# A change to a kernel

A Trainium2 kernel in Tile for eight cores. Each change is traced through the code before it is run; then its result is given, and at the end why.

## The inputs

From the reference program:

~~~python
kernel_name = 'mk_flamingo_gated_d1_seqx_r4_c63e45'
~~~

The reference program's inputs, by name, type and shape, before any split over the cores:

~~~text
x: bfloat16 [64, 128, 256]
ctx_1024: bfloat16 [64, 128, 256]
g_xattn: bfloat16 [1]
g_ffn: bfloat16 [1]
L0_xattn_Wq: bfloat16 [16, 256, 16]
L0_xattn_Wk: bfloat16 [16, 256, 16]
L0_xattn_Wv: bfloat16 [16, 256, 16]
L0_xattn_Wo: bfloat16 [256, 256]
L0_xattn_bo: bfloat16 [256]
L0_ffn_w1_w: bfloat16 [1024, 256]
L0_ffn_w1_s: bfloat16 [1024]
L0_ffn_w2_w: bfloat16 [1024, 256]
L0_ffn_w2_s: bfloat16 [1024]
L0_ffn_h1_w: bfloat16 [1024, 1024]
L0_ffn_h1_s: bfloat16 [1024]
L0_ffn_h2_w: bfloat16 [1024, 1024]
L0_ffn_h2_s: bfloat16 [1024]
L0_ffn_w3_w: bfloat16 [256, 1024]
L0_ffn_w3_s: bfloat16 [256]
~~~

## The kernel

This version passes the check below. Lines that stand in the diff are not repeated here, as marked.

~~~python
import concourse.bass as bass
# ... lines 2 to 7 stand in the diff
ALU = mybir.AluOpType
AX = mybir.AxisListType
NB = 8
P = 128
# ... lines 12 to 17 stand in the diff
def kernel(tc, ins, outs):
    nc = tc.nc
    x, ctx = ins["x"], ins["ctx_1024"]
    out = outs[0]
    from contextlib import ExitStack
    with ExitStack() as es:
        es.enter_context(nc.allow_low_precision("bf16 operands"))
        es.enter_context(nc.allow_non_contiguous_dma("weight layouts"))
        cst = es.enter_context(tc.tile_pool(name="cst", bufs=1))
# ... lines 27 to 34 stand in the diff
        wkk = cst.tile([P, 2, 16, 16], BF, name="wkk")
        wv = cst.tile([P, 2, 16, 16], BF, name="wv")
        woT = cst.tile([P, 2, E], BF, name="woT")
        w1T = cst.tile([P, 2, HID], BF, name="w1T")
        w2T = cst.tile([P, 2, HID], BF, name="w2T")
        h1T = cst.tile([P, 8, HID], BF, name="h1T")
# ... lines 41 to 262 stand in the diff
                cc.wait_inc(cc.sems[b], inc, acquire=[every[:, b]])
        for b in range(NB):
            nc.sync.dma_start(out=ov[b], in_=every[:, b])
~~~

## The check

Each version is built for the chip and then run in the instruction-level simulator with its race detector on. The run must end, and the outputs must be finite and agree with the reference within bounds. A version can fail by a data race, a semaphore race, a deadlock, NaN or inf, wrong values, a read of memory that it has not written, or a refusal by the build. The simulator fills memory that was never written with NaN and refuses most reads of bytes that still belong to an earlier tile. Tile gives a tile its slot at its first write; tiles of one tag take their slots in the order in which the code first writes them, while other ready work may be reordered; a deadlock over slots is found when the kernel is built.

## Change 1, to the kernel above

~~~diff
--- before.py
+++ after.py
@@ -2,6 +2,7 @@
 import concourse.tile as tile
 from concourse import mybir
 from concourse.masks import make_identity
+import numpy as np
 BF = mybir.dt.bfloat16
 F32 = mybir.dt.float32
 ACT = mybir.ActivationFunctionType
@@ -12,6 +13,90 @@
 E = 256
 HID = 1024
 G = 2
+N = G * P
+NG = NB // G
+class Plan:
+    LAT = 0.18
+    def __init__(self):
+        self.ops, self.writers, self.users, self.ready = [], {}, {}, {}
+        self.bufs, self.tag_of = {}, {}
+    def tile(self, key, tag, bufs):
+        self.tag_of[key] = tag
+        self.bufs[tag] = bufs
+    def op(self, engs, due, reads, writes, table=None, lag=None, after=()):
+        i = len(self.ops)
+        deps = {}
+        for k in reads:
+            if k in self.ready:
+                deps[("t", k)] = self.ready[k]
+            for w in self.writers.get(k, ()):
+                deps[w] = max(deps.get(w, -9.0), -(lag or {}).get(k, 0.0))
+            self.users.setdefault(k, []).append(i)
+        for w in after:
+            deps[w] = max(deps.get(w, -9.0), 0.0)
+        for k in writes:
+            self.writers.setdefault(k, []).append(i)
+            self.users.setdefault(k, []).append(i)
+        alloc = [k for k in writes if k in self.tag_of and len(self.writers[k]) == 1]
+        self.ops.append(dict(engs=engs, due=due, deps=deps, table=table, alloc=alloc, i=i))
+        return i
+    def run(self):
+        n = len(self.ops)
+        free, table = {}, [None]
+        fin, eng_of, left, order = {}, {}, set(range(n)), []
+        seq = {}
+        def start(o):
+            t = 0.0
+            for d, lag in o["deps"].items():
+                if isinstance(d, tuple):
+                    t = max(t, lag)
+                    continue
+                if d not in fin:
+                    return None
+                t = max(t, fin[d] + lag, 0.0)
+            for k in o["alloc"]:
+                tag = self.tag_of[k]
+                s = seq.setdefault(tag, [])
+                if len(s) >= self.bufs[tag]:
+                    for u in self.users[s[-self.bufs[tag]]]:
+                        if u not in fin:
+                            return None
+                        t = max(t, fin[u] + self.LAT)
+            return t
+        while left:
+            best = None
+            cand = {}
+            for i in left:
+                o = self.ops[i]
+                t = start(o)
+                if t is None:
+                    continue
+                for e, (cost, _) in o["engs"].items():
+                    lat = 0.0
+                    for d in o["deps"]:
+                        if not isinstance(d, tuple) and d in eng_of and eng_of[d] != e:
+                            lat = self.LAT
+                    sw = o["table"] is not None and table[0] is not None and o["table"] != table[0]
+                    cand.setdefault(e, []).append((max(t + lat, free.get(e, 0.0)), o["due"] + (8.0 if sw else 0.0), i, cost + (1.3 if sw else 0.0)))
+            for e, cs in cand.items():
+                t0 = min(c[0] for c in cs)
+                c = min((c for c in cs if c[0] <= t0 + 0.12), key=lambda c: (c[1], c[2]))
+                if best is None or (c[0], c[1]) < best[0]:
+                    best = ((c[0], c[1]), e, c)
+            assert best is not None, "no piece can go next"
+            _, e, (t, _, i, cost) = best
+            o = self.ops[i]
+            if o["table"] is not None:
+                table[0] = o["table"]
+            for k in o["alloc"]:
+                seq.setdefault(self.tag_of[k], []).append(k)
+            fin[i] = t + cost
+            free[e] = t + cost
+            eng_of[i] = e
+            left.discard(i)
+            order.append((t, len(order), e, i))
+        order.sort()
+        return order, fin
 def input_shard_spec():
     s = (("core_a", "core_b", "hbm"), None, None)
     return {"x": s, "ctx_1024": s}
@@ -27,8 +112,7 @@
         wk = es.enter_context(tc.tile_pool(name="wk", bufs=2))
         fb = es.enter_context(tc.tile_pool(name="fb", bufs=2))
         psS = es.enter_context(tc.tile_pool(name="psS", bufs=1, space=bass.MemoryType.PSUM))
-        psF = es.enter_context(tc.tile_pool(name="psF", bufs=2, space=bass.MemoryType.PSUM))
-        psM = es.enter_context(tc.tile_pool(name="psM", bufs=2, space=bass.MemoryType.PSUM))
+        psA = es.enter_context(tc.tile_pool(name="psA", bufs=4, space=bass.MemoryType.PSUM))
         xs = cst.tile([P, NB, E], BF, name="xs")
         ctxT = cst.tile([P, 2, NB * P], BF, name="ctxT")
         wq = cst.tile([P, 2, 16, 16], BF, name="wq")
@@ -41,222 +125,333 @@
         h2T = cst.tile([P, 8, HID], BF, name="h2T")
         w3T = cst.tile([P, 8, E], BF, name="w3T")
         ctxf = ctx.rearrange("b s e -> (b s) e")
-        nc.scalar.dma_start(out=xs[:, 0, :], in_=x[0])
-        nc.sync.dma_start_transpose(out=ctxT[:, :, 0:P], in_=ctxf[0:P, :])
-        for c in range(2):
-            nc.scalar.dma_start(out=wq[:, c], in_=ins["L0_xattn_Wq"][:, c * P:(c + 1) * P, :].rearrange("h p d -> p h d"))
-            nc.gpsimd.dma_start(out=wkk[:, c], in_=ins["L0_xattn_Wk"][:, c * P:(c + 1) * P, :].rearrange("h p d -> p h d"))
-        for c in range(2):
-            nc.scalar.dma_start(out=wv[:, c], in_=ins["L0_xattn_Wv"][:, c * P:(c + 1) * P, :].rearrange("h p d -> p h d"))
-        nc.scalar.dma_start(out=xs[:, 1:NB, :], in_=x[1:NB].rearrange("b s e -> s b e"))
-        nc.sync.dma_start_transpose(out=woT[:, :, :], in_=ins["L0_xattn_Wo"][:, :])
-        nc.sync.dma_start_transpose(out=ctxT[:, :, P:2 * P], in_=ctxf[P:2 * P, :])
-        nc.sync.dma_start_transpose(out=w1T[:, :, :], in_=ins["L0_ffn_w1_w"][:, :])
-        nc.sync.dma_start_transpose(out=w2T[:, :, :], in_=ins["L0_ffn_w2_w"][:, :])
-        nc.sync.dma_start_transpose(out=ctxT[:, :, 2 * P:], in_=ctxf[2 * P:, :])
-        for c in range(4):
-            nc.sync.dma_start_transpose(out=h1T[:, :, c * 256:(c + 1) * 256], in_=ins["L0_ffn_h1_w"][c * 256:(c + 1) * 256, :])
-        for c in range(4):
-            nc.sync.dma_start_transpose(out=h2T[:, :, c * 256:(c + 1) * 256], in_=ins["L0_ffn_h2_w"][c * 256:(c + 1) * 256, :])
-        nc.sync.dma_start_transpose(out=w3T[:, :, :], in_=ins["L0_ffn_w3_w"][:, :])
-        ident = cst.tile([P, P], BF, name="ident")
-        make_identity(nc, ident[:])
-        ones_c = cst.tile([P, 16], BF, name="ones_c")
-        nc.gpsimd.memset(ones_c[:], 1.0)
-        parm = cst.tile([P, 2], F32, name="parm")
-        nc.gpsimd.memset(parm[:, 0:1], 1.0)
-        nc.gpsimd.memset(parm[:, 1:2], 0.0)
-        for i in range(1, 8):
-            for par in range(2):
-                nc.gpsimd.affine_select(out=parm[:, par:par + 1], in_=parm[:, par:par + 1], compare_op=ALU.is_gt,
-                                        fill=float((i % 2) == par), base=16 * i, pattern=[[0, 1]], channel_multiplier=-1)
-        onehot = cst.tile([P, 4, P], BF, name="onehot")
-        nc.gpsimd.memset(onehot[:], 0.0)
-        for r in range(4):
-            nc.gpsimd.affine_select(out=onehot[:], in_=onehot[:], compare_op=ALU.not_equal, fill=-1.0,
-                                    base=-36 * r, pattern=[[-1, 4], [0, P]], channel_multiplier=1)
-        negh = cst.tile([P, NB], F32, name="negh")
-        nc.gpsimd.memset(negh[:], -0.5)
-        vaug, mrep = [], []
-        for i in range(2):
-            v = cst.tile([P, 16, 17], BF, name=f"vaug{i}")
-            nc.gpsimd.memset(v[:, :, 16:17], 1.0)
-            vaug.append(v)
-            m = cst.tile([P, 4, 32], BF, name=f"mrep{i}")
-            nc.gpsimd.memset(m[:], 0.0)
-            mrep.append(m)
-        sraw = cst.tile([32, P], BF, name="sraw")
-        for i, n in enumerate(("w1", "w2", "h1", "h2")):
-            nc.gpsimd.dma_start(out=sraw[8 * i:8 * i + 8, :], in_=ins[f"L0_ffn_{n}_s"].rearrange("(t p) -> t p", p=P))
-        scl = cst.tile([P, 32], F32, name="scl")
-        ps = psM.tile([P, 32], BF, name="ps_scl", tag="m")
-        nc.tensor.transpose(ps[:], sraw[:], ident[0:32, 0:32])
-        nc.vector.tensor_copy(scl[:], ps[:])
+        rows = np.arange(P)
+        tab = np.zeros((P, 8), np.float32)
+        tab[:, 0] = (rows // 16) % 2 == 0
+        tab[:, 1] = (rows // 16) % 2 == 1
+        for k in range(4):
+            tab[:, 2 + k] = -1.0 * (rows % 32 == 4 * (rows // 32) + k)
+        tabd = nc.inline_tensor(tab)
+        tabs = cst.tile([P, 8], F32, name="tabs")
         def bcast(ap, n):
             return ap.rearrange("(o n) -> o n", o=1).broadcast_to([P, n])
         gx = cst.tile([P, 1], BF, name="gx")
         gf = cst.tile([P, 1], BF, name="gf")
         bo_b = cst.tile([P, E], BF, name="bo_b")
         s3_b = cst.tile([P, E], BF, name="s3_b")
-        nc.gpsimd.dma_start(out=gx[:], in_=bcast(ins["g_xattn"], 1))
-        nc.gpsimd.dma_start(out=gf[:], in_=bcast(ins["g_ffn"], 1))
-        nc.gpsimd.dma_start(out=bo_b[:], in_=bcast(ins["L0_xattn_bo"], E))
-        nc.gpsimd.dma_start(out=s3_b[:], in_=bcast(ins["L0_ffn_w3_s"], E))
+        sraw = cst.tile([32, P], BF, name="sraw")
+        nc.sync.dma_start(out=xs[:, 0, :], in_=x[0])
+        nc.scalar.dma_start(out=xs[:, 1, :], in_=x[1])
+        nc.sync.dma_start(out=tabs[:], in_=tabd[:, :])
+        for c in range(2):
+            nc.scalar.dma_start(out=wq[:, c], in_=ins["L0_xattn_Wq"][:, c * P:(c + 1) * P, :].rearrange("h p d -> p h d"))
+        nc.sync.dma_start_transpose(out=ctxT[:, :, 0:2 * P], in_=ctxf[0:2 * P, :])
+        for c in range(2):
+            nc.scalar.dma_start(out=wkk[:, c], in_=ins["L0_xattn_Wk"][:, c * P:(c + 1) * P, :].rearrange("h p d -> p h d"))
+        nc.sync.dma_start(out=gx[:], in_=bcast(ins["g_xattn"], 1))
+        for c in range(2):
+            nc.sync.dma_start(out=wv[:, c], in_=ins["L0_xattn_Wv"][:, c * P:(c + 1) * P, :].rearrange("h p d -> p h d"))
+        nc.sync.dma_start(out=bo_b[:], in_=bcast(ins["L0_xattn_bo"], E))
+        nc.sync.dma_start(out=xs[:, 2:4, :], in_=x[2:4].rearrange("b s e -> s b e"))
+        nc.sync.dma_start_transpose(out=ctxT[:, :, 2 * P:4 * P], in_=ctxf[2 * P:4 * P, :])
+        nc.sync.dma_start_transpose(out=woT[:, :, :], in_=ins["L0_xattn_Wo"][:, :])
+        for i, n in enumerate(("w1", "w2", "h1", "h2")):
+            nc.sync.dma_start(out=sraw[8 * i:8 * i + 8, :], in_=ins[f"L0_ffn_{n}_s"].rearrange("(t p) -> t p", p=P))
+        nc.sync.dma_start_transpose(out=w1T[:, :, :], in_=ins["L0_ffn_w1_w"][:, :])
+        nc.sync.dma_start_transpose(out=w2T[:, :, :], in_=ins["L0_ffn_w2_w"][:, :])
+        for c in range(4):
+            nc.sync.dma_start_transpose(out=h1T[:, :, c * 256:(c + 1) * 256], in_=ins["L0_ffn_h1_w"][c * 256:(c + 1) * 256, :])
+        for c in range(4):
+            nc.sync.dma_start_transpose(out=h2T[:, :, c * 256:(c + 1) * 256], in_=ins["L0_ffn_h2_w"][c * 256:(c + 1) * 256, :])
+        nc.sync.dma_start_transpose(out=w3T[:, :, :], in_=ins["L0_ffn_w3_w"][:, :])
+        nc.sync.dma_start_transpose(out=ctxT[:, :, 4 * P:], in_=ctxf[4 * P:, :])
+        nc.sync.dma_start(out=xs[:, 4:NB, :], in_=x[4:NB].rearrange("b s e -> s b e"))
+        nc.sync.dma_start(out=gf[:], in_=bcast(ins["g_ffn"], 1))
+        nc.sync.dma_start(out=s3_b[:], in_=bcast(ins["L0_ffn_w3_s"], E))
+        negt = cst.tile([P, 1], F32, name="negt")
+        nc.gpsimd.memset(negt[:], -0.5)
+        ident = cst.tile([P, P], BF, name="ident")
+        make_identity(nc, ident[:])
+        cmask = cst.tile([P, P], BF, name="cmask")
+        nc.gpsimd.memset(cmask[:], 0.0)
+        nc.gpsimd.affine_select(out=cmask[:], in_=cmask[:], compare_op=ALU.is_ge, fill=-1e30, base=0,
+                                pattern=[[-1, P]], channel_multiplier=1)
+        pmask = cst.tile([P, P], BF, name="pmask")
+        nc.gpsimd.memset(pmask[:], 3e38)
+        nc.gpsimd.affine_select(out=pmask[:], in_=pmask[:], compare_op=ALU.is_ge, fill=0.0, base=0,
+                                pattern=[[1, P]], channel_multiplier=-1)
+        parm = tabs[:, 0:2]
+        negh = negt[:, 0:1]
+        onehot = cst.tile([P, 4, P], BF, name="onehot")
+        vaug = cst.tile([P, NB, 16, 17], BF, name="vaug")
+        mrep = [cst.tile([P, 4, 32], BF, name=f"mrep{i}") for i in range(2)]
+        nc.vector.memset(vaug[:, :, :, 16:17], 1.0)
+        for m in mrep:
+            nc.vector.memset(m[:], 0.0)
+        scl = cst.tile([P, 32], F32, name="scl")
+        sgl = cst.tile([P, 16], F32, name="sgl")
         tgx = cst.tile([P, 1], F32, name="tgx")
         tgf = cst.tile([P, 1], F32, name="tgf")
-        nc.scalar.activation(out=tgx[:], in_=gx[:], func=ACT.Tanh)
-        nc.scalar.activation(out=tgf[:], in_=gf[:], func=ACT.Tanh)
         bog = cst.tile([P, E], F32, name="bog")
         s3g = cst.tile([P, E], F32, name="s3g")
-        nc.gpsimd.tensor_scalar(bog[:], bo_b[:], tgx[:], None, ALU.mult)
-        nc.gpsimd.tensor_scalar(s3g[:], s3_b[:], tgf[:], None, ALU.mult)
         x2s = cst.tile([P, NB, E], F32, name="x2s")
         mine = cst.tile([P, NB, E], BF, name="mine")
-        def layernorm(src, dst):
-            st = wk.tile([P, 6], F32, name="st")
-            mv = wk.tile([P, 2], F32, name="mv")
-            ve = wk.tile([P, 1], F32, name="ve")
-            rs = wk.tile([P, 1], F32, name="rs")
-            nc.vector.bn_stats(st[:], src)
-            nc.vector.bn_aggr(mv[:], st[:])
-            nc.vector.tensor_scalar(ve[:], mv[:, 1:2], 1e-5, None, ALU.add)
-            nc.gpsimd.tensor_tensor(rs[:], ve[:], negh[:, 0:1], ALU.pow)
-            nc.vector.tensor_scalar(dst, src, mv[:, 0:1], rs[:], ALU.subtract, ALU.mult)
-        xn2T = {}
-        def attention(b):
-            xn = wk.tile([P, E], BF, name="xn")
-            layernorm(xs[:, b, :], xn[:])
-            pt = psM.tile([P, 2, P], BF, name="pt", tag="m")
-            for c in range(2):
-                nc.tensor.transpose(pt[:, c, :], xn[:, c * P:(c + 1) * P], ident[:])
-            xnT = wk.tile([P, 2, P], BF, name="xnT")
-            nc.vector.tensor_copy(xnT[:], pt[:])
+        every = cst.tile([P, NB, 8, E], BF, name="every")
+        pl = Plan()
+        T = {}
+        PE, AC, DV, PO = "PE", "ACT", "DVE", "POOL"
+        def tile(key, pool, shape, dt, tag, bufs):
+            pl.tile(key, tag, bufs)
+            kw = {} if pool is psA or pool is psS else {"bufs": bufs}
+            def get():
+                if key not in T:
+                    T[key] = pool.tile(shape, dt, name=tag, tag=tag, **kw)
+                return T[key]
+            return get
+        def psum(key, shape, dt=F32):
+            return tile(key, psA, shape, dt, "a", 4)
+        pl.ready.update(x0=2.6, x1=2.8, tabs=2.9, wq=5.55, wk=7.4, wv=9.2, bo=9.4, x2=9.8, x3=9.8, sraw=11.3, wo=10.7, gx=6.5, gf=36.5,
+                        x4=36.4, x5=36.4, x6=36.4, x7=36.4, w1=13.6, w2=15.7, w3=34.4, s3=36.6,
+                        **{f"ctx{b}": (5.0, 5.0, 10.3, 10.3, 35.5, 35.5, 35.5, 35.5)[b] for b in range(NB)},
+                        **{f"h{l}c{c}": 17.8 + 2.07 * (c + 4 * (l - 1)) for l in (1, 2) for c in range(4)})
+        T0, TP, SL = 26.0, 26.0, 1.3
+        gelus = {}
+        def consts():
+            pl.op({DV: (0.34, lambda: nc.vector.tensor_copy(onehot[:], tabs[:, 2:6].rearrange("p (k o) -> p k o", o=1).broadcast_to([P, 4, P])))},
+                  6.0, ["tabs"], ["onehot"])
+            pl.op({AC: (0.1, lambda: nc.scalar.activation(out=tgx[:], in_=gx[:], func=ACT.Tanh))}, 9.0, ["gx"], ["tgx"])
+            pl.op({PO: (0.9, lambda: nc.gpsimd.tensor_scalar(bog[:], bo_b[:], tgx[:], None, ALU.mult))}, 14.0, ["tgx", "bo"], ["bog"])
+            pl.op({AC: (0.1, lambda: nc.scalar.activation(out=tgf[:], in_=gf[:], func=ACT.Tanh))}, 36.0, ["gf"], ["tgf"])
+            pl.op({PO: (0.9, lambda: nc.gpsimd.tensor_scalar(s3g[:], s3_b[:], tgf[:], None, ALU.mult))}, 37.0, ["tgf", "s3"], ["s3g"])
+            ps = psum("ps_scl", [P, 32], BF)
+            pl.op({PE: (0.1, lambda: nc.tensor.transpose(ps()[:], sraw[:], ident[0:32, 0:32]))}, 15.0, ["sraw"], ["ps_scl"])
+            def f():
+                nc.vector.tensor_copy(scl[:], ps()[:])
+                nc.vector.tensor_scalar(sgl[:, 0:8], scl[:, 0:8], 0.5, None, ALU.mult)
+                nc.vector.tensor_tensor(sgl[:, 8:16], sgl[:, 0:8], scl[:, 8:16], ALU.mult)
+            pl.op({DV: (0.3, f)}, 15.0, ["ps_scl"], ["scl"])
+        def ln(key, src, srckey, dst, due):
+            mv = tile(("mv", key), wk, [P, 2], F32, "mv", 6)
+            ve = tile(("ve", key), wk, [P, 1], F32, "ve", 4)
+            rs = tile(("rs", key), wk, [P, 1], F32, "rs", 6)
+            def stats():
+                st = wk.tile([P, 6], F32, name="st", bufs=4)
+                nc.vector.bn_stats(st[:], src)
+                nc.vector.bn_aggr(mv()[:], st[:])
+                nc.vector.tensor_scalar(ve()[:], mv()[:, 1:2], 1e-5, None, ALU.add)
+            pl.op({DV: (0.55, stats)}, due, [srckey], [("mv", key), ("ve", key)])
+            pl.op({PO: (0.51, lambda: nc.gpsimd.tensor_tensor(rs()[:], ve()[:], negh, ALU.pow))}, due + 0.8, [("ve", key)], [("rs", key)])
+            pl.op({DV: (0.26, lambda: nc.vector.tensor_scalar(dst[0]()[:], src, mv()[:, 0:1], rs()[:], ALU.subtract, ALU.mult))}, due + 1.5,
+                  [srckey, ("mv", key), ("rs", key)], [dst[1]])
+        def transposes(key, src, srckey, dst, dstkey, due):
+            pt = psum(("pt", key), [P, 2, P], BF)
+            def f():
+                for c in range(2):
+                    nc.tensor.transpose(pt()[:, c, :], src()[:, c * P:(c + 1) * P], ident[:])
+            pl.op({PE: (0.25, f)}, due, [srckey], [("pt", key)])
+            pl.op({DV: (0.20, lambda: nc.vector.tensor_copy(dst(), pt()[:])),
+                   AC: (0.26, lambda: nc.scalar.activation(out=dst(), in_=pt()[:], func=ACT.Copy))}, due + 0.4, [("pt", key)], [dstkey])
+        def attention(b, d0, window):
             bs = slice(b * P, (b + 1) * P)
-            pq = psM.tile([P, 4, P], F32, name="pq", tag="m")
-            for hf in range(2):
+            K = lambda *a: (a[0], b, *a[1:])
+            xn = tile(K("xn"), wk, [P, E], BF, "xn", 3)
+            ln(("a", b), xs[:, b, :], f"x{b}", (xn, K("xn")), d0)
+            xnT = tile(K("xnT"), wk, [P, 2, P], BF, "xnT", 3)
+            transposes(("x", b), lambda: xn(), K("xn"), lambda: xnT()[:], K("xnT"), d0 + 2)
+            pq = psum(K("pq"), [P, 2, P])
+            pk = psum(K("pk"), [P, 2, P])
+            pv = psum(K("pv"), [P, E])
+            qT = tile(K("qT"), wk, [P, 2, P], BF, "qT", 6)
+            kz = tile(K("kz"), wk, [P, 2, 2, P], BF, "kz", 6)
+            def f():
+                for hf in range(2):
+                    for c in range(2):
+                        nc.tensor.matmul(pq()[:, hf, :], wq[:, c, 8 * hf:8 * hf + 8, :].rearrange("p h d -> p (h d)"), xnT()[:, c, :], start=c == 0, stop=c == 1)
+            pl.op({PE: (0.35, f)}, d0 + 3, [K("xnT"), "wq"], [K("pq")])
+            pl.op({AC: (0.27, lambda: nc.scalar.activation(out=qT()[:], in_=pq()[:], func=ACT.Copy)),
+                   DV: (0.34, lambda: nc.vector.tensor_copy(qT()[:], pq()[:]))}, d0 + 3.5, [K("pq")], [K("qT")])
+            def f():
+                for hf in range(2):
+                    for c in range(2):
+                        nc.tensor.matmul(pk()[:, hf, :], wkk[:, c, 8 * hf:8 * hf + 8, :].rearrange("p h d -> p (h d)"), ctxT[:, c, bs], start=c == 0, stop=c == 1)
+            pl.op({PE: (0.35, f)}, d0 + 2.5, [f"ctx{b}", "wk"], [K("pk")])
+            for i in range(2):
+                pl.op({DV: (0.39, lambda i=i: nc.vector.tensor_scalar(kz()[:, :, i, :], pk()[:], parm[:, i:i + 1], None, ALU.mult)),
+                       AC: (0.36, lambda i=i: nc.scalar.activation(out=kz()[:, :, i, :], in_=pk()[:], func=ACT.Copy, scale=parm[:, i:i + 1]))}, d0 + 3.3, [K("pk"), "tabs"], [K("kz")])
+            def f():
                 for c in range(2):
-                    nc.tensor.matmul(pq[:, hf, :], wq[:, c, 8 * hf:8 * hf + 8, :].rearrange("p h d -> p (h d)"), xnT[:, c, :], start=c == 0, stop=c == 1)
-            for hf in range(2):
+                    nc.tensor.matmul(pv()[:], ctxT[:, c, bs], wv[:, c].rearrange("p h d -> p (h d)"), start=c == 0, stop=c == 1)
+            pl.op({PE: (0.30, f)}, d0 + 7, [f"ctx{b}", "wv"], [K("pv")])
+            pl.op({AC: (0.27, lambda: nc.scalar.activation(out=vaug[:, b, :, 0:16], in_=pv()[:].rearrange("p (h d) -> p h d", d=16), func=ACT.Copy)),
+                   DV: (0.34, lambda: nc.vector.tensor_copy(vaug[:, b, :, 0:16], pv()[:].rearrange("p (h d) -> p h d", d=16)))}, d0 + 7.5, [K("pv")], [K("va")])
+            s1 = [tile(K("s1", r), psS, [P, 4, P], F32, f"sc{r}", 1) for r in range(4)]
+            sS = tile(K("sS"), wk, [P, 4, 4, P], BF, "sS", 3)
+            tr = tile(K("tr"), wk, [P, 4, 4, 64], BF, "tr", 3)
+            def f():
+                for hf in range(2):
+                    for r in range(4):
+                        rr = slice(32 * r, 32 * r + 32)
+                        nc.tensor.matmul(s1[r]()[:, 2 * hf:2 * hf + 2, :], qT()[rr, hf, :], kz()[rr, hf, :, :], start=True, stop=True)
+            pl.op({PE: (0.5, f)}, d0 + 5, [K("qT"), K("kz")], [K("s1", r) for r in range(4)])
+            pick = {}
+            for r in range(4):
+                def act(r=r):
+                    pick[r] = 1
+                    nc.scalar.activation(out=sS()[:, r], in_=s1[r]()[:], func=ACT.Copy)
+                def dve(r=r):
+                    nc.vector.tensor_tensor(sS()[:, r], s1[r]()[:], cmask[:].rearrange("p (o t) -> p o t", o=1).broadcast_to([P, 4, P]), ALU.add)
+                def mask(r=r):
+                    nc.gpsimd.affine_select(out=sS()[:, r], in_=sS()[:, r], compare_op=ALU.is_ge, fill=-1e30, base=0,
+                                            pattern=[[0, 4], [-1, P]], channel_multiplier=1)
+                if r in DVE_R:
+                    pl.op({DV: (0.6, dve)}, d0 + 5.6, [K("s1", r)], [K("sS", r)] if r else [K("sS", r), K("sS")])
+                else:
+                    pl.op({AC: (0.48, act)}, d0 + 5.6, [K("s1", r)], [K("s1c", r)] if r else [K("s1c", r), K("sS")])
+                    pl.op({PO: (0.58, mask)}, d0 + 6.2, [K("s1c", r)], [K("sS", r)])
+            for r0 in (1, 0):
+                pl.op({DV: (0.34, lambda r0=r0: nc.vector.tensor_tensor(tr()[:, r0::2], sS()[:, r0::2, :, 0:64], sS()[:, r0::2, :, 64:128], ALU.max))},
+                      d0 + 7, [K("sS"), K("sS", r0), K("sS", r0 + 2)], [K("tr")])
+            mr = mrep[b % 2]
+            def f():
+                tf = tr()[:].rearrange("p r k t -> p (r k) t")
+                for w in (32, 16, 8, 4, 2):
+                    nc.vector.tensor_tensor(tf[:, :, 0:w], tf[:, :, 0:w], tf[:, :, w:2 * w], ALU.max)
+                nc.vector.tensor_tensor(mr[:, :, 0:16],
+                                        tf[:, :, 0].rearrange("p (o h) -> p o h", o=1).broadcast_to([P, 4, 16]),
+                                        tf[:, :, 1].rearrange("p (o h) -> p o h", o=1).broadcast_to([P, 4, 16]), ALU.max)
+            pl.tile(K("mr"), f"mr{b % 2}", 1)
+            pl.op({DV: (1.1, f)}, d0 + 7.6, [K("tr")], [K("mr")])
+            pm = psum(K("pm"), [P, P], BF)
+            mT = tile(K("mT"), wk, [P, P], BF, "mT", 4)
+            pl.op({PE: (0.18, lambda: nc.tensor.transpose(pm()[:], mr[:].rearrange("p a b -> p (a b)"), ident[:]))}, d0 + 8.7, [K("mr")], [K("pm")])
+            pl.op({DV: (0.13, lambda: nc.vector.tensor_copy(mT()[:], pm()[:])),
+                   AC: (0.16, lambda: nc.scalar.activation(out=mT()[:], in_=pm()[:], func=ACT.Copy))}, d0 + 9, [K("pm")], [K("mT")])
+            s2 = [tile(K("s2", r), psS, [P, 4, P], F32, f"sc{r}", 1) for r in range(4)]
+            pT = tile(K("pT"), wk, [P, 4, 4, P], BF, "pT", 3)
+            def f():
+                for k in range(4):
+                    hf, par = k // 2, k % 2
+                    for r in range(4):
+                        rr = slice(32 * r, 32 * r + 32)
+                        nc.tensor.matmul(s2[r]()[:, k, :], kz()[rr, hf, par, :], qT()[rr, hf, :], start=True, stop=False)
+                    for r in range(4):
+                        rr = slice(32 * r, 32 * r + 32)
+                        nc.tensor.matmul(s2[r]()[:, k, :], onehot[rr, k, :], mT()[rr, :], start=False, stop=True)
+            pl.op({PE: (0.8, f)}, d0 + 10, [K("kz"), K("qT"), K("mT"), "onehot"], [K("s2", r) for r in range(4)], after=window[0])
+            exps = []
+            for r in range(4):
+                exps.append(pl.op({AC: (0.48, lambda r=r: nc.scalar.activation(out=pT()[:, r], in_=s2[r]()[:], func=ACT.Exp, scale=0.25))},
+                                  d0 + 11, [K("s2", r)], [K("pe", r)] if r else [K("pe", r), K("pT")], table="exp", after=window[1]))
+                pl.op({PO: (0.58, lambda r=r: nc.gpsimd.affine_select(out=pT()[:, r], in_=pT()[:, r], compare_op=ALU.is_ge, fill=0.0, base=0,
+                                                                      pattern=[[0, 4], [1, P]], channel_multiplier=-1)),
+                       DV: (0.34, lambda r=r: nc.vector.tensor_tensor(pT()[:, r], pT()[:, r], pmask[:].rearrange("p (o t) -> p o t", o=1).broadcast_to([P, 4, P]), ALU.min))},
+                      d0 + 11.6, [K("pe", r), K("pT")], [K("pm", r)])
+            po = psum(K("po"), [P, 16, 17])
+            on = tile(K("on"), wk, [P, 16, 16], BF, "on", 3)
+            def f():
+                for r in range(4):
+                    for k in range(4):
+                        h = 8 * (k // 2) + 2 * r + k % 2
+                        nc.tensor.matmul(po()[:, h, :], pT()[:, r, k, :], vaug[:, b, h, :], start=True, stop=True)
+            pl.op({PE: (0.5, f)}, d0 + 14, [K("va"), K("pT")] + [K("pm", r) for r in range(4)], [K("po")], lag={K("pm", 3): 0.3, K("pm", 2): 0.2})
+            def f():
+                rc = wk.tile([P, 16], F32, name="rc")
+                nc.vector.reciprocal(rc[:], po()[:, :, 16])
+                nc.vector.tensor_tensor(on()[:], po()[:, :, 0:16], rc[:].rearrange("p (h o) -> p h o", o=1).broadcast_to([P, 16, 16]), ALU.mult)
+            pl.op({DV: (0.65, f)}, d0 + 14.7, [K("po")], [K("on")])
+            oT = tile(K("oT"), wk, [P, 2, P], BF, "oT", 3)
+            transposes(("o", b), lambda: on()[:].rearrange("p h d -> p (h d)"), K("on"), lambda: oT()[:], K("oT"), d0 + 15.5)
+            xb = tile(K("xb"), wk, [P, E], F32, "xb", 3)
+            pl.op({PO: (0.65, lambda: nc.gpsimd.tensor_tensor(xb()[:], xs[:, b, :], bog[:], ALU.add))}, d0 + 13, ["bog", f"x{b}"], [K("xb")])
+            py = psum(K("py"), [P, E])
+            def f():
                 for c in range(2):
-                    nc.tensor.matmul(pq[:, 2 + hf, :], wkk[:, c, 8 * hf:8 * hf + 8, :].rearrange("p h d -> p (h d)"), ctxT[:, c, bs], start=c == 0, stop=c == 1)
-            qT = wk.tile([P, 2, P], BF, name="qT")
-            nc.vector.tensor_copy(qT[:], pq[:, 0:2, :])
-            kz = wk.tile([P, 2, 2, P], BF, name="kz")
-            nc.vector.tensor_scalar(kz[:, :, 0, :], pq[:, 2:4, :], parm[:, 0:1], None, ALU.mult)
-            nc.scalar.activation(out=kz[:, :, 1, :], in_=pq[:, 2:4, :], func=ACT.Copy, scale=parm[:, 1:2])
-            pv = psM.tile([P, E], F32, name="pv", tag="m")
-            for c in range(2):
-                nc.tensor.matmul(pv[:], ctxT[:, c, bs], wv[:, c].rearrange("p h d -> p (h d)"), start=c == 0, stop=c == 1)
-            va = vaug[b % 2]
-            nc.scalar.activation(out=va[:, :, 0:16], in_=pv[:].rearrange("p (h d) -> p h d", d=16), func=ACT.Copy)
-            sS = wk.tile([P, 4, 4, P], BF, name="sS")
-            s1 = [psS.tile([P, 4, P], F32, name=f"s1_{r}", tag=f"sc{r}") for r in range(4)]
-            for hf in range(2):
-                for r in range(4):
-                    rr = slice(32 * r, 32 * r + 32)
-                    nc.tensor.matmul(s1[r][:, 2 * hf:2 * hf + 2, :], qT[rr, hf, :], kz[rr, hf, :, :], start=True, stop=True)
-            for r in range(4):
-                nc.scalar.activation(out=sS[:, r], in_=s1[r][:], func=ACT.Copy)
-                nc.gpsimd.affine_select(out=sS[:, r], in_=sS[:, r], compare_op=ALU.is_ge, fill=-1e30, base=0,
-                                        pattern=[[0, 4], [-1, P]], channel_multiplier=1)
-            sv = sS[:].rearrange("p r k t -> p (r k) t")
-            tr = wk.tile([P, 16, 64], BF, name="tr")
-            nc.vector.tensor_tensor(tr[:], sv[:, :, 0:64], sv[:, :, 64:128], ALU.max)
-            for w in (32, 16, 8, 4, 2):
-                nc.vector.tensor_tensor(tr[:, :, 0:w], tr[:, :, 0:w], tr[:, :, w:2 * w], ALU.max)
-            mr = mrep[b % 2]
-            nc.vector.tensor_tensor(mr[:, :, 0:16],
-                                    tr[:, :, 0].rearrange("p (o h) -> p o h", o=1).broadcast_to([P, 4, 16]),
-                                    tr[:, :, 1].rearrange("p (o h) -> p o h", o=1).broadcast_to([P, 4, 16]), ALU.max)
-            pm = psM.tile([P, P], BF, name="pm", tag="m")
-            nc.tensor.transpose(pm[:], mr[:].rearrange("p a b -> p (a b)"), ident[:])
-            mT = wk.tile([P, P], BF, name="mT")
-            nc.vector.tensor_copy(mT[:], pm[:])
-            pT = wk.tile([P, 4, 4, P], BF, name="pT")
-            s2 = [psS.tile([P, 4, P], F32, name=f"s2_{r}", tag=f"sc{r}") for r in range(4)]
-            for k in range(4):
-                hf, par = k // 2, k % 2
-                for r in range(4):
-                    rr = slice(32 * r, 32 * r + 32)
-                    nc.tensor.matmul(s2[r][:, k, :], kz[rr, hf, par, :], qT[rr, hf, :], start=True, stop=False)
-                for r in range(4):
-                    rr = slice(32 * r, 32 * r + 32)
-                    nc.tensor.matmul(s2[r][:, k, :], onehot[rr, k, :], mT[rr, :], start=False, stop=True)
-            for r in range(4):
-                nc.scalar.activation(out=pT[:, r], in_=s2[r][:], func=ACT.Exp, scale=0.25)
-                nc.gpsimd.affine_select(out=pT[:, r], in_=pT[:, r], compare_op=ALU.is_ge, fill=0.0, base=0,
-                                        pattern=[[0, 4], [1, P]], channel_multiplier=-1)
-            po = psM.tile([P, 16, 17], F32, name="po", tag="m")
-            for r in range(4):
-                for k in range(4):
-                    h = 8 * (k // 2) + 2 * r + k % 2
-                    nc.tensor.matmul(po[:, h, :], pT[:, r, k, :], va[:, h, :], start=True, stop=True)
-            rc = wk.tile([P, 16], F32, name="rc")
-            nc.vector.reciprocal(rc[:], po[:, :, 16])
-            on = wk.tile([P, 16, 16], BF, name="on")
-            nc.vector.tensor_tensor(on[:], po[:, :, 0:16], rc[:].rearrange("p (h o) -> p h o", o=1).broadcast_to([P, 16, 16]), ALU.mult)
-            onf = on[:].rearrange("p h d -> p (h d)")
-            pt2 = psM.tile([P, 2, P], BF, name="pt2", tag="m")
-            for c in range(2):
-                nc.tensor.transpose(pt2[:, c, :], onf[:, c * P:(c + 1) * P], ident[:])
-            oT = wk.tile([P, 2, P], BF, name="oT")
-            nc.vector.tensor_copy(oT[:], pt2[:])
-            py = psM.tile([P, E], F32, name="py", tag="m")
-            for c in range(2):
-                nc.tensor.matmul(py[:], oT[:, c, :], woT[:, c, :], start=c == 0, stop=c == 1)
-            xb = wk.tile([P, E], F32, name="xb")
-            nc.gpsimd.tensor_tensor(xb[:], xs[:, b, :], bog[:], ALU.add)
-            nc.vector.scalar_tensor_tensor(x2s[:, b, :], py[:], tgx[:], xb[:], ALU.mult, ALU.add)
-            xn2 = wk.tile([P, E], BF, name="xn2")
-            layernorm(x2s[:, b, :], xn2[:])
-            pt3 = psM.tile([P, 2, P], BF, name="pt3", tag="m")
-            for c in range(2):
-                nc.tensor.transpose(pt3[:, c, :], xn2[:, c * P:(c + 1) * P], ident[:])
-            g = b // G
-            if g not in xn2T:
-                xn2T[g] = fb.tile([P, 2, G * P], BF, name="xn2T")
-            j = b % G
-            nc.vector.tensor_copy(xn2T[g][:, :, j * P:(j + 1) * P], pt3[:])
-        N = G * P
-        def ffn(g):
-            xt = xn2T[g]
-            ga = fb.tile([P, 8, N], BF, name="ga")
+                    nc.tensor.matmul(py()[:], oT()[:, c, :], woT[:, c, :], start=c == 0, stop=c == 1)
+            pl.op({PE: (0.3, f)}, d0 + 16.5, [K("oT"), "wo"], [K("py")])
+            pl.op({DV: (0.36, lambda: nc.vector.scalar_tensor_tensor(x2s[:, b, :], py()[:], tgx[:], xb()[:], ALU.mult, ALU.add))}, d0 + 17,
+                  [K("py"), K("xb"), "tgx"], [K("x2")])
+            xn2 = tile(K("xn2"), wk, [P, E], BF, "xn2", 3)
+            ln(("f", b), x2s[:, b, :], K("x2"), (xn2, K("xn2")), d0 + 17.5)
+            g, j = b // G, b % G
+            transposes(("f", b), lambda: xn2(), K("xn2"), lambda: xn2T[:, g, :, j * P:(j + 1) * P], ("xn2T", g), d0 + 20)
+            return exps
+        xn2T = cst.tile([P, NG, 2, N], BF, name="xn2T")
+        sends = {}
+        def ffn_first(g, due):
+            ga = tile(("h", g, 1), fb, [P, 8, N], BF, "hh1", 2)
             for t in range(8):
-                pf = psF.tile([P, 2, N], F32, name="pf", tag="f")
+                pf = psum(("f1", g, t), [P, 2, N])
+                th = tile(("th", g, t), wk, [P, N], F32, "th", 3)
+                u1 = tile(("u1", g, t), wk, [P, N], F32, "u1", 3)
                 ts = slice(t * P, (t + 1) * P)
-                for i, w in enumerate((w1T, w2T)):
-                    for c in range(2):
-                        nc.tensor.matmul(pf[:, i, :], w[:, c, ts], xt[:, c, :], start=c == 0, stop=c == 1)
-                sl = wk.tile([P, N], F32, name="sl")
-                nc.scalar.activation(out=sl[:], in_=pf[:, 0, :], func=ACT.Silu, scale=scl[:, t:t + 1])
-                nc.vector.scalar_tensor_tensor(ga[:, t, :], pf[:, 1, :], scl[:, 8 + t:9 + t], sl[:], ALU.mult, ALU.mult)
-            cur = ga
-            for li, w in enumerate((h1T, h2T)):
-                nx = fb.tile([P, 8, N], BF, name=f"hh{li}")
+                def f(pf=pf, ts=ts):
+                    for i, w in enumerate((w1T, w2T)):
+                        for c in range(2):
+                            nc.tensor.matmul(pf()[:, i, :], w[:, c, ts], xn2T[:, g, c, :], start=c == 0, stop=c == 1)
+                d = due(t)
+                pl.op({PE: (0.55, f)}, d, [("xn2T", g), "w1", "w2"], [("f1", g, t)])
+                pl.op({AC: (0.36, lambda pf=pf, th=th, t=t: nc.scalar.activation(out=th()[:], in_=pf()[:, 0, :], func=ACT.Tanh, scale=sgl[:, t:t + 1]))},
+                      d, [("f1", g, t), "scl"], [("th", g, t)])
+                pl.op({DV: (0.36, lambda pf=pf, th=th, u1=u1: nc.vector.scalar_tensor_tensor(u1()[:], th()[:], 1.0, pf()[:, 0, :], ALU.add, ALU.mult))},
+                      d, [("th", g, t), ("f1", g, t)], [("u1", g, t)])
+                pl.op({DV: (0.42, lambda pf=pf, u1=u1, t=t: nc.vector.scalar_tensor_tensor(ga()[:, t, :], pf()[:, 1, :], sgl[:, 8 + t:9 + t], u1()[:], ALU.mult, ALU.mult))},
+                      d, [("u1", g, t), ("f1", g, t)], [("h", g, 1, t)] + ([("h", g, 1)] if t == 0 else []))
+        def ffn_rest(g, due, before2, before3):
+            get = {1: tile(("h", g, 1), fb, [P, 8, N], BF, "hh1", 2)}
+            for li in (2, 3):
+                get[li] = tile(("h", g, li), fb, [P, 8, N], BF, f"hh{li}", 2)
+                w = (h1T, h2T)[li - 2]
                 for t in range(8):
+                    pf = psum(("fh", g, li, t), [P, N])
                     ts = slice(t * P, (t + 1) * P)
-                    pf = psF.tile([P, N], F32, name="pf2", tag="f")
-                    for c in range(8):
-                        nc.tensor.matmul(pf[:], w[:, c, ts], cur[:, c, :], start=c == 0, stop=c == 7)
-                    s0 = 16 + 8 * li + t
-                    nc.scalar.activation(out=nx[:, t, :], in_=pf[:], func=ACT.Gelu, scale=scl[:, s0:s0 + 1])
-                cur = nx
+                    def f(pf=pf, ts=ts, cur=get[li - 1], w=w):
+                        for c in range(8):
+                            nc.tensor.matmul(pf()[:], w[:, c, ts], cur()[:, c, :], start=c == 0, stop=c == 7)
+                    d = due(8 * (li - 2) + t)
+                    pl.op({PE: (1.07, f)}, d, [("h", g, li - 1, c) for c in range(8)] + [("h", g, li - 1), f"h{li - 1}c{t // 2}"], [("fh", g, li, t)],
+                          lag={("h", g, li - 1, c): 0.13 * c for c in range(8)})
+                    s0 = 8 * li + t
+                    gelus[g, li, t] = pl.op({AC: (0.36, lambda pf=pf, nx=get[li], t=t, s0=s0: nc.scalar.activation(out=nx()[:, t, :], in_=pf()[:], func=ACT.Gelu, scale=scl[:, s0:s0 + 1]))},
+                                            d, [("fh", g, li, t), "scl"], [("h", g, li, t)] + ([("h", g, li)] if t == 0 else []),
+                                            table="gelu", after=(before2, before3)[li - 2])
             for j in range(G):
                 b = g * G + j
-                pf = psF.tile([P, E], F32, name="pf3", tag="f")
-                for c in range(8):
-                    nc.tensor.matmul(pf[:], cur[:, c, j * P:(j + 1) * P], w3T[:, c, :], start=c == 0, stop=c == 7)
-                yt = wk.tile([P, E], F32, name="yt")
-                nc.vector.tensor_tensor(yt[:], pf[:], s3g[:], ALU.mult)
-                nc.gpsimd.tensor_tensor(mine[:, b, :], yt[:], x2s[:, b, :], ALU.add)
-        for b in range(2 * G):
-            attention(b)
-        for g in range(NB // G):
-            ffn(g)
-            for b in range((g + 2) * G, min((g + 3) * G, NB)):
-                attention(b)
-        every = cst.tile([P, NB, 8, E], BF, name="every")
+                pf = psum(("f3", g, j), [P, E])
+                yt = tile(("yt", b), wk, [P, E], F32, "yt", 3)
+                def f(pf=pf, j=j, cur=get[3]):
+                    for c in range(8):
+                        nc.tensor.matmul(pf()[:], cur()[:, c, j * P:(j + 1) * P], w3T[:, c, :], start=c == 0, stop=c == 7)
+                d = due(16 + j)
+                pl.op({PE: (1.2, f)}, d, [("h", g, 3, c) for c in range(8)] + [("h", g, 3), "w3"], [("f3", g, j)],
+                      lag={("h", g, 3, c): 0.13 * c for c in range(8)})
+                pl.op({DV: (0.36, lambda pf=pf, yt=yt: nc.vector.tensor_tensor(yt()[:], pf()[:], s3g[:], ALU.mult))}, d, [("f3", g, j), "s3g"], [("yt", b)])
+                def f(yt=yt, b=b):
+                    sends[b] = nc.gpsimd.tensor_tensor(mine[:, b, :], yt()[:], x2s[:, b, :], ALU.add)
+                pl.op({PO: (0.7, f)}, d, [("yt", b), ("x2", b)], [("mine", b)])
+        DVE_R = (3,)
+        consts()
+        ex = {n: [] for n in range(NG + 1)}
+        def block_attention(n, d0, window):
+            for j in range(G):
+                ex[n] += attention(n * G + j, d0 + 3 * j, window)
+        start = lambda g: T0 + TP * g
+        block_attention(0, 0.0, ((), ()))
+        block_attention(1, 14.0, ((), ()))
+        def first(g):
+            ffn_first(g, (lambda t: 23.0 + 0.4 * t) if g == 0 else (lambda t: start(g) - 12 + SL * t))
+        first(0)
+        first(1)
+        for g in range(NG):
+            ffn_rest(g, lambda s, g=g: start(g) + SL * s, ex[g + 1] if g + 1 < NG else (), ())
+            if g + 2 < NG:
+                block_attention(g + 2, start(g + 1) - 16.0, ([gelus[g, 3, 4]], [gelus[g, 3, 7]]))
+                first(g + 2)
+        order, fin = pl.run()
+        with tc.manual_schedule(engines={mybir.EngineType.PE, mybir.EngineType.Activation, mybir.EngineType.DVE, mybir.EngineType.Pool}):
+            for _, _, e, i in order:
+                pl.ops[i]["engs"][e][1]()
         ov = out.rearrange("(r b) s e -> b s r e", b=NB)
+        tc.hold_ready_signals([list(range(8))], behind=sends[1].ins)
         with tc.collective(replica_groups=[list(range(8))], shared_outs=[every[:]], sems=NB) as cc:
             for b in range(NB):
                 inc = cc.remote_dma_broadcast_einops(every[:, b], mine[:, b], remote_sem=cc.sems[b], repeat="R p f -> S p R f")
~~~

### Trace

1. Hunks in order.
 - `import numpy as np`: feeds `tab`.
 - `Plan`: a cost model holding ops, deps, tag slots and engine times; `run` returns a sorted `order`.
 - Pools: `psF`/`psM` give way to `psA`, 4 buffers of tag "a"; `psS` keeps sc0..sc3.
 - Loads move to the sync and scalar queues; `parm` and `onehot` come from `tabs`; `vaug` becomes per-batch; `cmask`, `pmask`, `sgl` and `every` are declared here.
 - `ln`, `transposes`, `attention`, `ffn_first` and `ffn_rest` become lists of closures; Silu becomes Tanh plus two vector ops.
 - The closures are called in `order` inside `tc.manual_schedule`; `tc.hold_ready_signals` precedes the collective.

2. PSUM. `psS` has four tags of [P,4,P] F32, 2048 B each, so four banks. `psA` has four slots; its largest tile is [P,2,N] F32, 2*256*4 = 2048 B. The total is eight banks, which is all of them.

3. SBUF, in bytes per partition.
 - Weights and inputs: xs 4096, ctxT 4096, wq/wkk/wv 3072, woT 1024, w1T/w2T 8192, h1T/h2T 32768, w3T 4096, together 57344.
 - Other constants: every 32768, x2s 8192, mine 4096, xn2T 4096, vaug 4352, bog/s3g 2048, bo_b/s3_b 1024, onehot 1024, ident/cmask/pmask 768, mrep 512, sraw 256, scl/sgl 192, together 59328.
 - `fb`: three tags * 2 * 4096 = 24576.
 - `wk`: sS 12288, pT 12288, tr 6144, kz 6144, qT 3072, xb/th/u1/yt 12288, xn/xnT/on/oT/xn2 7680, mT 1024, together 60928.
 - The sum is 202176, plus about 1 KiB of small tiles. The Trainium skill (SBUF) gives about 208 KiB usable, 212992 B. About 10 KB remains, so this fits.

4. New arithmetic. `sgl[:, 0:8]` is s1/2 and `sgl[:, 8:16]` is s1*s2/2. With p the first product, `u1` = (tanh(s1*p/2)+1)*p, and `ga` = p2*(s1*s2/2)*u1 = s2*p2*silu(s1*p). The values agree. `tab[:, 2+k]` is -1 at row 32r+4r+k, the old 36r pattern plus k. `pmask` is 3e38 where column >= row and 0 elsewhere; the minimum with a positive exponential keeps or zeroes it, as the old fill of 0.0 did.

5. Operand legality. Every Pool closure (pow, `bog`, `s3g`, `affine_select`, `xb`, `mine`) touches SBUF tiles only. Vector ops on PSUM read one tensor from it each: `u1` reads `th()` in SBUF and `pf()[:, 0, :]`. Nothing illegal appears. `tabs`, `negt`, `ident`, `vaug` ones and `mrep` zeros are all written in code above the scheduled block.

6. Does `order` always put a writer before its reader? Each dependency is stored as `-(lag or {}).get(k, 0.0)`, and `start` computes `t = max(t, fin[d] + lag, 0.0)`. A reader may thus be given a start before its writer's finish. It is a candidate only once the writer is in `fin`, so the selection order is topological. The last lines of `run`, however, are `order.append((t, len(order), e, i))` and `order.sort()`, which re-sort by start time. Selection order is then no protection. The question is whether any lag exceeds the writer's own cost.

7. The attention lag: `lag={K("pm", 3): 0.3, K("pm", 2): 0.2}`. The writers cost 0.58 on Pool or 0.34 on DVE. The reader starts no earlier than fin - 0.3 + 0.18; the writer starts at fin - 0.34 at the latest. The writer sorts first in both cases, so this lag is harmless.

8. The feed-forward lag: `lag={("h", g, li - 1, c): 0.13 * c for c in range(8)}` and the same for layer 3. At c = 7 the lag is 0.91. The writer of `("h", g, li, 7)` is the Gelu, cost 0.36 on ACT. The key `("h", g, li)` without lag has only t = 0 as its writer, so it does not bind t = 7. By dependency, the reader may start at fin - 0.91 + 0.18 = fin - 0.73, while the Gelu starts at fin - 0.36. The dependency alone lets the reader sort ahead by 0.37. Could the PE's own occupancy cover that?

9. Tail, g = 3, layer 3. Let A be the finish of PE op `("fh", 3, 3, 7)`.
 - Gelu 7 is on another engine, so it starts at A + 0.18 or later and ends at A + 0.54 or later.
 - `("f3", 3, 0)`: dependency time is A + 0.54 - 0.73 = A - 0.19, and `free["PE"]` is A. Its t is A.
 - Earlier Gelus: Gelu 6 is fed by a PE op ending at A - 1.07, so it ends near A - 0.53 and with lag 0.78 it does not bind. Gelu 0 is long done, since ACT takes 0.36 per 1.07 of PE.
 - PSUM: tag "a" has four slots, so `f3` needs the users of `fh(3,3,4)`, done about 2.7 before A.
 - Other PE work: every other group's due is at least 26 earlier and it is the last group, so nothing else remains to fill PE between A and A + 0.18.
 So `f3(3,0)` gets t = A and Gelu 7 gets t = A + 0.18. If ACT delays the Gelu by s, the reader moves to max(A - 0.19 + s, A), still below A + 0.18 + s.

10. Effect on emission. `order` lists `f3(3,0)` before Gelu 7, and `pl.ops[i]["engs"][e][1]()` calls them in that sequence. The closure issues all eight matmuls, the last reading `cur()[:, 7, j * P:(j + 1) * P]`. Nothing has written that slice of this `hh3` tile yet; `nx()[:, t, :]` for t = 7 is traced afterwards. Dependencies come from access history in traced order, so the matmul gets no wait on the Gelu, and the Gelu instead waits on the matmul. There is an order between them, hence no data race, but it is the wrong one. `hh3` has two buffers, so group 3 reuses the slot of group 1 and the slice still belongs to that earlier tile.

11. Do earlier places do likewise? The layer 2 to layer 3 joint of each group has the same shape; where other PE work fills the gap the order survives, otherwise the slice is unwritten (groups 0 and 1 are in fresh slots). The layer 1 to layer 2 joint has a DVE writer of 0.42, also shorter than 0.91 - 0.18. All these give the same kind of fault, perhaps sooner.

12. Remaining places. `sends[1]` is set by the `mine` closure before use. Slot bookkeeping for `sS` counts only r = 0 as the allocating op while r = 3 may write first; with three buffers no cycle shows. How `hold_ready_signals` acts inside the builder is not on the page, and the Trainium skill does not say.

13. Weighing. The inverted order of step 9 holds in the plan itself, on every run, since the plan is deterministic. The forecast is a matmul reading the eighth slice of a hidden tile before its Gelu has written it: bytes never written, or still an earlier tile's. NaN in an output is the rival label; a refusal by the build is a lesser one.

Verdict before the run: it reads memory that it has not written, or goes out of bounds (chance of passing: 14 in 100).

### Result

The version read memory that it had not written, or went out of bounds.

~~~text
concourse.bass_interp.WorkerFailure: Worker process crashed during simulation: 1 (exit code 1), 2 (exit code 1), 3 (exit code 1), 4 (exit code 1), 5 (exit code 1), 6 (exit code 1), 7 (exit code 1), 8 (exit code 1)
Worker 1 raised RuntimeError: Attempt to read data for sbuf tensor hh1_1745 (id: 226) accessed memory that's potentially conflicting with
- hh1_736 (line 208, id: 110)
(The other workers' errors are in this exception's `raised`, and on stderr.)
~~~

## Trying a fix

Step 11's joint from layer 1 to layer 2: the lagged matmul sorts before the vector write of its last slice. `hh1_1745` is therefore read where `hh1_736` still owns the bytes, line 208 being its entry. Dropping `order.sort()` mends every such joint; selection order is topological.

~~~diff
--- before.py
+++ after.py
@@ -96,5 +96,4 @@
             left.discard(i)
             order.append((t, len(order), e, i))
-        order.sort()
         return order, fin
 def input_shard_spec():
~~~

An op is selected only after all its writers and the users of its old slot, so closures now follow their producers. Each engine keeps its order, because its planned start times never decrease. No space is added. Partial writers of `sS`, `pT` and `kz` can still precede the op that books the slot, and the first fault may hide a wrong value or a collective race; both seem less likely than a pass. Chance of passing: 83 in 100.

The patched version passed the check.

The pass confirms that emitting in selection order closes the fault; the patched version was not run on a chip. The patch cures it, adds no wait beyond what the data needs, and keeps every lag. The forecast's "An op is selected only after all its writers and the users of its old slot" is too wide: `start` checks slot users only for keys in `alloc`. A partial writer of `sS`, `pT` or `kz` can therefore still be selected before those users; the pass shows no fault from this in this plan.

## Why change 1 failed

The rule comes from `run`: selection order is topological, since `start` returns None while `d not in fin`, but start-time order need not be once a lag exceeds the writer's own cost plus the added latency. Tile takes dependencies from the order in which the closures are called. The first kernel wrote `ga` and then read it in plain program order, which protected these lines. A chip would be harmed too: the emitted program multiplies stale values.

The trace in hindsight. The real cause was reached: steps 6 and 8 tie the lag and the re-sort together, and step 10 follows them to a slot still holding an earlier tile.

The worked example was `hh3` in the last group; the tile reported was `hh1`, the joint that step 11 named with "perhaps sooner". That shows the joint whose read was refused on worker 1.

One claim of step 9 is false: "every other group's due is at least 26 earlier". `f3(2,1)` is due at 78 + 22.1 = 100.1 and `f3(3,0)` at 104 + 20.8 = 124.8, which is 24.7 earlier. The argument there survives.

Step 12's doubts about `sS` slots and `hold_ready_signals` lie in code that the patched version keeps, and it passed the check.

To carry over. Where a planner lets a reader start before its writer finishes and then emits code sorted by start time, compare each allowed lead, less the added latency, with the writer's own cost; a larger lead can trace the read before the write when the reader's engine is free.
